# A change to a kernel

A Trainium2 kernel in raw Bass. Each change is traced through the code before it is run; then its result is given, and at the end why.

## The inputs

The reference program's inputs, by name, type and shape:

~~~text
x: float32 [3327, 256]
adj: float32 [3327, 3327]
L0_gnn_W1: float32 [256, 64]
L0_gnn_W2: float32 [64, 64]
L0_gnn_W3: float32 [256, 64]
L0_gnn_U1: float32 [2, 256, 256]
L0_gnn_U2: float32 [2, 256, 256]
L0_gnn_U3: float32 [2, 256, 256]
L0_gnn_gamma: float32 [256]
L0_gnn_beta: float32 [256]
L2_gnn_W: float32 [256]
L3_gnn_weight: float32 [256, 256]
L3_gnn_bias: float32 [256]
~~~

## The kernel

This version passes the check below. Parts that the changes do not touch are left out, as marked.

~~~python
# ... lines 1 to 3 stand in the diff
F32, F16, I32 = mybir.dt.float32, mybir.dt.float16, mybir.dt.int32
ALU = mybir.AluOpType
ACT = mybir.ActivationFunctionType
AX = mybir.AxisListType
P = 128
N = 3327
T = (N + P - 1) // P
NP = T * P
D = 256
DK = 64
HALF = T // 2
CH = HALF * P
LC = 512
NLC = (NP + LC - 1) // LC
STEPS = 2
LN_EPS = 1e-5
P_NUC = 0.9
SCALE_A = 256.0
SCALE_P = 4096.0
SCALE_U = 64.0
T_LOW, T_HIGH = 2.5e-5, 1.1
HALVINGS = (3, 4)
SECANTS = (0, 2)
# ... lines 27 to 35 stand in the diff
        def sb(name, shape, dt=F32):
            return ctx.enter_context(nc.sbuf_tensor(name, shape, dt))
        def sem(name):
            return ctx.enter_context(nc.semaphore(name))
        def dram(name, shape, dt):
            return nc.dram_tensor(name, shape, dt, kind="Internal").ap()
        dx_h = dram("dx_h", [NP, D], F16)
        dx_l = dram("dx_l", [NP, D], F16)
        d_h = dram("d_h", [NP, D], F32)
        d_y = dram("d_y", [NP, D], F32)
        m0h = sb("m0h", [P, T, D + 2], F16)
        m0l = sb("m0l", [P, T, D], F16)
        wide = sb("wide", [P, 4 * T * D // 2])
        fbh = wide[:, 0:T * D].bitcast(F16).rearrange("p (t c) -> p t c", t=T)
        fbl = wide[:, T * D:2 * T * D].bitcast(F16).rearrange("p (t c) -> p t c", t=T)
        xr = wide[:, 0:T * D].rearrange("p (t c) -> p t c", t=T)
        yr = wide[:, T * D:2 * T * D].rearrange("p (t c) -> p t c", t=T)
        csum = xr[:, :, D // 2:D]
        m1 = wide[:, T * D:2 * T * D].bitcast(F16).rearrange("p (s t c) -> p s t c", s=2, t=T)
        q_s = sb("q_s", [P, NP], F16)
        k_h = sb("k_h", [P, NP], F16)
        k_l = sb("k_l", [P, NP], F16)
        e = sb("e", [P, NP])
        xt_h = e[:, :].bitcast(F16).rearrange("p (d n) -> p d n", d=2)
        pb = sb("pb", [P, 2, NP], F16)
# ... lines 61 to 63 left out
        pt = sb("pt", [P, 2, T, P], F16)
        a32 = sb("a32", [P, 2, CH])
        a_h = sb("a_h", [P, 2, CH], F16)
        a_l = sb("a_l", [P, 2, CH], F16)
        dump = sb("dump", [P, NP], F16)
        u_h = sb("u_h", [P, 12, D], F16)
        u_l = sb("u_l", [P, 12, D], F16)
        ut = sb("ut", [P, 3, 2, 4, P], F16)
        r6h = sb("r6h", [P, 6 * D], F16)
        r6l = sb("r6l", [P, 6 * D], F16)
        r2h, r2l = r6h[:, 3 * D:6 * D], r6l[:, 3 * D:6 * D]
        stage = sb("stage", [P, 2, D + 2])
        wq_h = sb("wq_h", [P, 5, P], F16)
# ... lines 77 to 86 stand in the diff
        rrs = sb("rrs", [P, T])
        rcs = sb("rcs", [P, T])
        dis = sb("dis", [P, T])
        mean = sb("mean", [P, T, 2])
        rstd = sb("rstd", [P, T])
        bst = sb("bst", [P, 8])
        cand = sb("cand", [P, max(SEG) * 8])
        srt = sb("srt", [P, max(SORTED)])
# ... lines 95 to 101 stand in the diff
        hf = sb("hf", [P, 2])
        t2 = sb("t2", [P, 2])
        t3 = sb("t3", [P, 2])
        flag = sb("flag", [P, 32])
# ... lines 106 to 117 stand in the diff
        accs = [psum("acc0"), psum("acc1")]
        acc_p = psum("acc_p")
        acc_z = psum("acc_z")
        acc_x = psum("acc_x")
        tp = [accs[1][:, :].bitcast(F16), acc_x[:, :].bitcast(F16)]
        sp_steps = sem("sp_steps")
        x_in, w_in, u_in = sem("x_in"), sem("w_in"), sem("u_in")
        consts_made = sem("consts_made")
        wq_hi, wq_split, u_hi, u_lo = sem("wq_hi"), sem("wq_split"), sem("u_hi"), sem("u_lo")
        var_ready, std_ready = sem("var_ready"), sem("std_ready")
        relu_ready, m0_hi, m0_lo = sem("relu_ready"), sem("m0_hi"), sem("m0_lo")
        h_out = sem("h_out")
        m0_in = sem("m0_in")
        xt_ready, xt_hi, xt_lo = sem("xt_ready"), sem("xt_hi"), sem("xt_lo")
        tp_ready, tp_taken = sem("tp_ready"), sem("tp_taken")
# ... lines 133 to 139 stand in the diff
        hi_done, lo_done, col_done = sem("hi_done"), sem("lo_done"), sem("col_done")
        chunk_used = sem("chunk_used")
        s_taken = sem("s_taken")
        fb_made = sem("fb_made")
        xa_out = sem("xa_out")
        h_in, y_made, y_out = sem("h_in"), sem("y_made"), sem("y_out")
        r6_in, z_ready = sem("r6_in"), sem("z_ready")
        cnt_taken, root_ready = sem("cnt_taken"), sem("root_ready")
        op_made = sem("op_made")
        g_ready, g_made = sem("g_ready"), sem("g_made")
        row_made, row_out = sem("row_made"), sem("row_out")
# ... lines 151 to 171 left out
        w3_s = dump[:, 0:4 * D].bitcast(F32).rearrange("p (d c) -> p d c", d=2)
# ... lines 173 to 175 left out
        def _(sp):
            def load_a(pass_no, i, b):
                g = chunk(pass_no, i, b)
                src = adj_n if pass_no == 4 else adj_t
# ... lines 180 to 182 left out
                    dma_wait(sp, col_done, g - 1)
                elif pass_no == 1 and isinstance(i, int) and i == 0:
                    dma_wait(sp, col_done, 2 * T)
                sp.dma_start(a32[:, b, :], src[i, :, b, :]).then_inc(a_in[b], 16)
            sp.dma_start(xr, tiles(x)).then_inc(x_in, 16)
            w5 = wst.rearrange("p (a c) -> p a c", a=5)
            for dup in range(2):
                half = slice(dup * DK, (dup + 1) * DK)
                sp.dma_start(w5[:, 0:2, half], W1.rearrange("(d p) c -> p d c", p=P)).then_inc(w_in, 16)
# ... lines 192 to 199 stand in the diff
                    first = (3 * s + n) * 2 * D
                    sp.dma_start(ust[:, first:first + 2 * D].rearrange("p (d c) -> p d c", d=2),
                                 U[s].rearrange("(d p) c -> p d c", p=P)).then_inc(u_in, 16)
            for b in range(2):
                load_a(0, 0, b)
            dma_wait(sp, m0_lo, 1)
            sp.dma_start(tiles(d_h), xr).then_inc(h_out, 16)
            sp.dma_start(tiles(dx_h), m0h[:, :, 0:D]).then_inc(h_out, 16)
            sp.dma_start(tiles(dx_l), m0l[:, :, :]).then_inc(h_out, 16)
# ... lines 209 to 231 left out
            def hidden_in(i):
                dma_wait(sp, y_made, i)
                sp.dma_start(stage[:, 0, 0:D], rows(d_h, i)).then_inc(h_in, 16)
# ... lines 235 to 240 left out
            def y_rows_out(i):
                dma_wait(sp, y_made, i + 1)
                sp.dma_start(rows(d_y, i), stage[:, 1, 0:D]).then_inc(y_out, 16)
# ... lines 244 to 251 left out
                operands_before(i)
                y_rows_out(i - 1)
            step1(0)
            step1(1)
            with sp.Fori(2, T - 1) as i:
                step1(i)
            step1(T - 1)
            hidden_in(T - 1)
            y_rows_out(T - 1)
# ... lines 261 to 266 stand in the diff
            for pass_no in (2, 3, 4):
                def layer(i, pass_no=pass_no):
                    if not (pass_no == 4 and isinstance(i, int) and i == T - 1):
                        next_chunks(pass_no, i)
                    if not (isinstance(i, int) and i == 0):
                        if pass_no == 4:
                            result_out(i - 1)
                layer(0)
                layer(1)
                with sp.Fori(2, T - 1) as i:
                    layer(i)
                layer(T - 1)
            result_out(T - 1)
            dma_wait(sp, row_out, 16 * T)
        @block.gpsimd
        def _(pool):
# ... lines 283 to 292 stand in the diff
            pool.affine_select(out=ident[:, :], in_=ident[:, :], compare_op=ALU.not_equal, fill=SCALE_A,
                               base=0, pattern=[[-1, P]], channel_multiplier=1).then_inc(consts_made, 1)
            pool.wait_ge(h_out, 48)
            pool.memset(csum, 0.0)
            pool.drain()
            with pool.Fori(0, T) as i:
                for b in range(2):
                    half = slice(b * HALF, (b + 1) * HALF)
                    pool.wait_ge(a_in[b], 16 * (i + 1))
                    pool.tensor_tensor(csum[:, half, :], csum[:, half, :],
                                       a32[:, b, :].rearrange("p (t c) -> p t c", t=HALF),
                                       ALU.add).then_inc(col_done, 1)
        @block.scalar
        def _(act):
            def split_hi(pass_no, i, b):
                act.wait_ge(a_in[b], 16 * (T * pass_no + i + 1))
                wait(act, chunk_used, chunk(pass_no, i, b) - 1)
# ... lines 310 to 320 stand in the diff
            roots(1)
            operand_hi(1, xr)
            act.wait_ge(u_in, 16 * 6)
            act.activation(u_h[:, :, :].rearrange("p a c -> p (a c)"), ust, ACT.Copy, scale=SCALE_U).then_inc(u_hi, 1)
            def take_group(n, dst, width=8 * P):
                act.wait_ge(tp_ready, n[0] + 1)
                act.activation(dst, tp[n[1] % 2][:, 0:width], ACT.Copy).then_inc(tp_taken, 1)
            def take_weights(s, i):
                wait(act, attn_ready, s * T + i)
                flat = pt[:, :, :, :].rearrange("p s t c -> p (s t c)")
                for g in range(PG):
                    w = min(8 * P, 2 * NP - g * 8 * P)
# ... lines 333 to 344 left out
                        act.wait_ge(xt_ready, T * s + t + 1)
                        act.activation(xt_h[:, :, bass.ts(t, P)],
                                       accs[b][:, 0:2 * P].rearrange("p (d c) -> p d c", d=2),
                                       ACT.Copy).then_inc(xt_hi, 1)
            for s in range(STEPS):
                take_xt(s)
                if s == 0:
                    act.wait_ge(u_lo, 1)
                def scores(i, s=s):
# ... lines 354 to 359 stand in the diff
                        take_weights(s, i - 1)
                        if s == 1:
                            take_operands(i - 1)
                    for b in range(2):
                        cols = slice(b * CH, (b + 1) * CH)
                        act.wait_ge(kept_ready, 2 * (s * T + i) + b + 1)
                        act.activation(pb[:, 0, cols], e[:, cols], ACT.Copy, scale=SCALE_P).then_inc(ph_done, 1)
                scores(0)
# ... lines 368 to 374 left out
            roots(3)
            operand_hi(2, yr)
            act.wait_ge(var_ready, 4)
            act.activation(dis[:, :], rcs[:, :], ACT.Sqrt).then_inc(std_ready, 1)
            for pass_no in (2, 3, 4):
                def root(i, pass_no=pass_no):
                    if pass_no == 2:
                        act.wait_ge(cnt_taken, i + 1)
# ... lines 383 to 389 stand in the diff
                def layer(i, pass_no=pass_no):
                    split_hi(pass_no, i, 0)
                    if pass_no == 3 and not (isinstance(i, int) and i < 2):
                        take_hidden(i - 2)
                    split_hi(pass_no, i, 1)
                    root(i - 1)
                for b in range(2):
                    split_hi(pass_no, 0, b)
# ... lines 398 to 407 left out
        def _(v):
            def ts(*a, **k):
                return v.tensor_scalar(*a, **k)
            def split_lo(pass_no, i, b):
                g = chunk(pass_no, i, b)
                v.wait_ge(hi_done, g + 1)
                v.scalar_tensor_tensor(a_l[:, b, :], a32[:, b, :], SCALE_A, a_h[:, b, :],
                                       ALU.mult, ALU.subtract).then_inc(lo_done, 1)
            def statistics(t, src):
                v.bn_stats(bst[:, 0:6], src)
# ... lines 418 to 420 left out
                v.tensor_copy(mean[:, t, :], bst[:, 6:8])
            def batched_stats(src, n):
                with v.Fori(0, T) as t:
                    statistics(t, src[:, t, :])
                v.drain().then_inc(var_ready, 1)
                v.wait_ge(std_ready, n)
                v.reciprocal(rstd[:, :], rstd[:, :])
                v.drain()
            def apply(dst, src):
                with v.Fori(0, T) as t:
                    ts(dst[:, t, :], src[:, t, :], mean[:, t, 0:1], rstd[:, bass.ds(t, 1)], ALU.subtract, ALU.mult)
                v.drain()
            v.wait_ge(wq_hi, 1)
            v.scalar_tensor_tensor(w3_l[:, :, :], w3_s[:, :, :], SCALE_U, w3_h[:, :, :], ALU.mult, ALU.subtract)
            v.scalar_tensor_tensor(wq_l[:, :, :].rearrange("p a c -> p (a c)"), wst, SCALE_U,
                                   wq_h[:, :, :].rearrange("p a c -> p (a c)"), ALU.mult, ALU.subtract).then_inc(wq_split, 1)
            v.wait_ge(x_in, 16)
            batched_stats(xr, 1)
            apply(xr, xr)
            ts(wide[:, 0:T * D], wide[:, 0:T * D], 0.0, None, ALU.max).then_inc(relu_ready, 1)
            v.wait_ge(m0_hi, 1)
            v.tensor_tensor(m0l[:, :, :], xr, m0h[:, :, 0:D], ALU.subtract).then_inc(m0_lo, 1)
            v.wait_ge(u_hi, 1)
            v.scalar_tensor_tensor(u_l[:, :, :].rearrange("p a c -> p (a c)"), ust, SCALE_U,
                                   u_h[:, :, :].rearrange("p a c -> p (a c)"), ALU.mult, ALU.subtract).then_inc(u_lo, 1)
            v.wait_ge(h_out, 48)
            def projections(s):
                qh, ql = dump[0:DK, 0:LC], dump[0:DK, LC:2 * LC]
# ... lines 449 to 456 left out
                for c in range(NLC):
                    w = min(LC, NP - c * LC)
                    cols = slice(c * LC, c * LC + w)
                    n = 3 * (NLC * s + c)
# ... lines 461 to 463 left out
                    v.scalar_tensor_tensor(k_l[:, cols], acc_x[:, 0:w], 1 / SCALE_U, k_h[:, cols],
                                           ALU.mult, ALU.subtract).then_inc(prj_taken, 1)
# ... lines 466 to 468 left out
                    v.scalar_tensor_tensor(ql[:, 0:w], acc_z[0:DK, 0:w], 1 / SCALE_U, qh[:, 0:w],
                                           ALU.mult, ALU.subtract).then_inc(prj_taken, 1)
                    v.wait_ge(prj_ready, n + 3)
                    ts(q_s[:, cols], acc_p[:, 0:w], 1 / SCALE_U, None, ALU.mult)
                    v.drain()
                    v.scalar_tensor_tensor(q_s[DK:P, cols], acc_p[DK:P, 0:w], 1 / SCALE_U, q_s[DK:P, cols],
                                           ALU.mult, ALU.subtract).then_inc(prj_taken, 1)
            def take_logits(s, i):
                v.drain()
                for c in range(NLC):
                    w = min(LC, N - c * LC)
                    v.wait_ge(logit_ready, NLC * (s * T + i) + c + 1)
# ... lines 481 to 495 stand in the diff
                v.drain()
                v.tensor_tensor(lf[:, :], lf[:, :], t2[:, :], ALU.max)
# ... lines 498 to 504 stand in the diff
                v.reciprocal(col["wf"], col["wf"])
                v.tensor_tensor(col["w"], col["w"], lf[:, 1:2], ALU.subtract)
                v.drain()
                v.tensor_tensor(col["w"], col["w"], col["wf"], ALU.mult)
                v.drain()
                ts(col["w"], col["w"], 0.0 if ahead else 0.03, 1.0 if ahead else 0.97, ALU.max, ALU.min)
                v.drain()
# ... lines 512 to 524 stand in the diff
                v.tensor_copy(col["t"], hf[:, 0:1])
                mass_above(hf[:, 0:1], col["Ft"])
                v.tensor_tensor(col["q1"], col["c"], col["Ft"], ALU.subtract)
                v.reciprocal(col["inv"], col["t"])
                v.drain()
                v.tensor_tensor(col["q1"], col["q1"], col["inv"], ALU.mult)
                v.drain()
                ts(col["m"], col["q1"], 0.5, 1.0, ALU.max, ALU.add)
                v.drain()
            def drop_surplus():
                ts(dump[:, :], e[:, :], col["t"], None, ALU.is_equal)
                ts(col["inv"], col["t"], HALF_ULP, None, ALU.mult)
                v.drain()
                v.tensor_tensor(col["inv"], col["inv"], col["t"], ALU.add)
                v.tensor_tensor_scan(win[:, 0:NP], dump[:, :], dump[:, :], 0.0, ALU.add, ALU.max)
                v.drain()
                ts(win[:, 0:NP], win[:, 0:NP], col["m"], col["inv"], ALU.is_ge, ALU.mult)
                v.drain()
                v.scalar_tensor_tensor(dump[:, :], win[:, 0:NP], col["t"], e[:, :], ALU.max, ALU.is_le)
                v.drain()
            def find_threshold(s, i, midway=lambda: None):
# ... lines 546 to 577 stand in the diff
                v.drain()
                for g in range(nseg):
                    v.max(cand[:, 8 * g:8 * g + 8], win[:, g * segw:(g + 1) * segw])
                midway()
                v.tensor_tensor(ex[:, 0:1], col["Z"], col["gl"], ALU.subtract)
                v.drain()
                v.reduce_max(col["s8"], cand[:, 0:8 * nseg].rearrange("p (g k) -> p g k", k=8)[:, :, 7], AX.X)
                ts(col["unres"], ex[:, 0:1], col["c"], None, ALU.is_ge)
                v.drain()
                for r in range(nsort // 8):
                    v.max(srt[:, 8 * r:8 * r + 8], cand[:, 0:8 * nseg])
                    v.drain()
                    if r < nsort // 8 - 1:
# ... lines 591 to 597 stand in the diff
                v.drain()
                v.tensor_tensor(tmp[:, 0:nsort], pen[:, 0:nsort], top, ALU.add)
                v.tensor_tensor(col["unres"], col["unres"], col["g"], ALU.max)
                v.drain()
                v.tensor_reduce(col["t"], tmp[:, 0:nsort], AX.X, ALU.min)
                v.drain()
                ts(tmp[:, 0:nsort], tmp[:, 0:nsort], col["t"], None, ALU.is_equal, ALU.add, accum_out=col["m"])
                v.tensor_tensor(col["g2"], col["s8"], col["t"], ALU.is_ge)
                if s == 0:
                    ts(win[:, 0:nsort], top, col["t"], None, ALU.is_equal, ALU.add, accum_out=col["part"])
                    v.tensor_tensor(col["g"], srt[:, nsort - 1:nsort], col["t"], ALU.is_equal)
                v.drain()
                v.tensor_tensor(col["unres"], col["unres"], col["g2"], ALU.max)
                if s == 0:
                    v.tensor_tensor(col["part"], col["part"], col["m"], ALU.is_gt)
                v.drain()
                ts(col["m"], col["m"], 1.0, None, ALU.add)
                if s == 0:
                    v.tensor_tensor(col["part"], col["part"], col["g"], ALU.max)
                    v.drain()
                    v.scalar_tensor_tensor(flag[:, 0:1], col["unres"], 8192.0, col["part"], ALU.mult, ALU.add)
                else:
                    v.drain()
                    ts(flag[:, 0:1], col["unres"], 8192.0, None, ALU.mult)
# ... lines 622 to 624 left out
                v.reduce_max(col["cnt"], flag_t[:, :], AX.X)
                v.drain()
                v.tensor_copy(flag_i[:, :], col["cnt"])
# ... lines 628 to 630 left out
                if s == 0:
                    with v.If(worst > 8191):
                        exact_path()
                    with v.If(worst > 0):
                        drop_surplus()
                        v.tensor_tensor(e[:, :], dump[:, :], e[:, :], ALU.mult)
                        v.drain()
                    for b in range(2):
                        cols = slice(b * CH, (b + 1) * CH)
                        v.scalar_tensor_tensor(e[:, cols], e[:, cols], col["t"], e[:, cols], ALU.is_ge, ALU.mult,
                                               accum_out=zk[:, b:b + 1])
                        v.drain().then_inc(kept_ready, 1)
                else:
# ... lines 644 to 646 left out
                    for b in range(2):
                        cols = slice(b * CH, (b + 1) * CH)
                        v.scalar_tensor_tensor(e[:, cols], dump[:, cols], 1.0, e[:, cols], ALU.mult, ALU.mult,
                                               accum_out=zk[:, b:b + 1])
                        v.drain().then_inc(kept_ready, 1)
            def weights_lo(s, i):
                for b in range(2):
                    cols = slice(b * CH, (b + 1) * CH)
                    v.wait_ge(ph_done, 2 * (s * T + i) + b + 1)
                    v.scalar_tensor_tensor(pb[:, 1, cols], e[:, cols], SCALE_P, pb[:, 0, cols],
                                           ALU.mult, ALU.subtract).then_inc(pl_done, 1)
            def take_s(s, i):
# ... lines 659 to 661 left out
                if s == 0:
                    one = bass.ds(i, 1)
                    ts(col["deg"], acc[:, D:D + 1], SCALE_A * 1e-12, None, ALU.max)
                    v.drain()
                    v.reciprocal(rrs[:, one], col["deg"])
# ... lines 667 to 669 left out
                    v.scalar_tensor_tensor(fbl[:, i, 0:D], acc[:, 0:D], rrs[:, one], fbh[:, i, 0:D],
                                           ALU.mult, ALU.subtract).then_inc(s_taken, 1)
                else:
# ... lines 673 to 677 left out
                    v.scalar_tensor_tensor(r2l[:, 0:D], acc[:, 0:D], rrs[:, one], r2h[:, 0:D],
                                           ALU.mult, ALU.subtract)
                    v.scalar_tensor_tensor(r2l[:, D:2 * D], acc[:, D:2 * D], rcs[:, one], r2h[:, D:2 * D],
                                           ALU.mult, ALU.subtract).then_inc(s_taken, 1)
            def norm_factor():
                v.drain()
                v.tensor_tensor(col["Zk"], zk[:, 0:1], zk[:, 1:2], ALU.add)
                v.drain()
                ts(col["rz"], col["Zk"], SCALE_P, None, ALU.mult)
                v.drain()
                v.reciprocal(col["rz"], col["rz"])
                v.drain()
            def take_attention(s, i):
# ... lines 691 to 693 left out
                ts(r2h[:, 2 * D:3 * D], acc_p[:, 0:D], col["rz"], None, ALU.mult)
                v.drain()
                v.scalar_tensor_tensor(r2l[:, 2 * D:3 * D], acc_p[:, 0:D], col["rz"], r2h[:, 2 * D:3 * D],
                                       ALU.mult, ALU.subtract).then_inc(attn_taken, 1)
                v.drain()
            def take_z(i):
# ... lines 700 to 703 left out
                v.scalar_tensor_tensor(stage[:, 1, 0:D], acc_z[:, 0:D], 1 / SCALE_U, stage[:, 0, 0:D],
                                       ALU.mult, ALU.add).then_inc(y_made, 1)
            for s in range(STEPS):
                if s == 1:
                    v.wait_ge(col_done, 2 * T)
                    v.reduce_sum(colsum[:, :], csum, AX.X)
                    v.drain()
                    ts(rcs[:, :], colsum[:, :], 1.0, 1e-12, ALU.add, ALU.max)
# ... lines 712 to 716 left out
                    v.reciprocal(rstd[:, :], rrs[:, :])
                    v.drain()
                    v.tensor_tensor(rstd[:, :], rstd[:, :], rcs[:, :], ALU.mult)
                    v.drain()
                    with v.Fori(0, T) as i:
                        one = bass.ds(i, 1)
                        v.tensor_tensor(stage[:, 0, 0:D], fbh[:, i, 0:D], fbl[:, i, 0:D], ALU.add)
                        v.drain()
                        ts(fbh[:, i, D:2 * D], stage[:, 0, 0:D], rstd[:, one], None, ALU.mult)
                        v.drain()
                        v.scalar_tensor_tensor(fbl[:, i, D:2 * D], stage[:, 0, 0:D], rstd[:, one],
                                               fbh[:, i, D:2 * D], ALU.mult, ALU.subtract)
                        v.drain()
                    v.drain().then_inc(fb_made, 1)
# ... lines 731 to 742 stand in the diff
                weights_lo(s, 0)
                take_s(s, 0)
                def tile(i, s=s):
                    head(i)
                    find_threshold(s, i, lambda: take_attention(s, i - 1))
                    norm_factor()
                    weights_lo(s, i)
                    if s == 1:
                        take_z(i - 1)
                    take_s(s, i)
                tile(1)
                with v.Fori(2, T) as i:
                    tile(i)
# ... lines 756 to 767 stand in the diff
            batched_stats(xr, 3)
            apply(yr, xr)
            flat = wide[:, T * D:2 * T * D]
            ts(flat, flat, 0.0, None, ALU.max).then_inc(relu_ready, 1)
            v.wait_ge(m0_hi, 2)
            v.tensor_tensor(m0l[:, :, :], yr, m0h[:, :, 0:D], ALU.subtract).then_inc(m0_lo, 1)
            v.reciprocal(rcs[:, :], colsum[:, :]).then_inc(var_ready, 1)
            v.wait_ge(std_ready, 4)
            for pass_no in (2, 3, 4):
# ... lines 777 to 781 left out
                def take(i, pass_no=pass_no):
                    v.drain()
                    v.wait_ge(chunk_used, chunk(pass_no, i, 1) + 1)
                    if pass_no == 2:
                        v.tensor_copy(stage[:, 1, 0:D + 1], accs[1][:, 0:D + 1])
                        v.tensor_copy(stage[:, 0, 0:D + 1], accs[0][:, 0:D + 1]).then_inc(s_taken, 1)
                        v.drain().then_inc(cnt_taken, 1)
                    elif pass_no == 3:
                        v.scalar_tensor_tensor(xr[:, i, :], accs[0][:, 0:D], 1 / SCALE_A, xr[:, i, :],
                                               ALU.mult, ALU.add).then_inc(s_taken, 1)
                    else:
                        ts(stage[:, 0, 0:D], accs[0][:, 0:D], dis[:, bass.ds(i, 1)], 1 / SCALE_A, ALU.mult,
                           ALU.mult).then_inc(s_taken, 1)
                    v.drain()
# ... lines 796 to 802 stand in the diff
                    if pass_no == 2:
                        v.wait_ge(root_ready, i + 1)
                        ts(col["cnt"], col["cnt"], 1e-12, None, ALU.max)
                        v.drain()
                        v.reciprocal(col["inv"], col["cnt"])
                        v.drain()
                        ts(col["inv"], col["inv"], SCALE_A, None, ALU.mult)
                        v.drain()
                        v.scalar_tensor_tensor(stage[:, 0, 0:D + 1], stage[:, 1, 0:D + 1], col["inv"],
                                               stage[:, 0, 0:D + 1], ALU.mult, ALU.add)
                        v.drain()
                        v.reciprocal(col["deg"], stage[:, 0, D:D + 1])
                        v.drain()
                        v.scalar_tensor_tensor(xr[:, i, :], stage[:, 0, 0:D], col["deg"], xr[:, i, :],
                                               ALU.mult, ALU.add)
                        v.drain()
                    v.bn_stats(bst[:, 0:6], xr[:, i, :])
                    v.drain()
                    v.bn_aggr(mean[:, 0, :], bst[:, 0:6])
                    v.drain().then_inc(var_ready, 1)
                    v.wait_ge(std_ready, 4 + T * (pass_no - 2) + i + 1)
                    v.reciprocal(col["inv"], rstd[:, 0:1])
                    v.drain()
# ... lines 826 to 832 stand in the diff
                        v.drain()
                        v.tensor_tensor(m1[:, 1, i, :], stage[:, 1, 0:D], m1[:, 0, i, :],
                                        ALU.subtract).then_inc(op_made, 1)
                    else:
                        wait(v, tp_ready, LAST_GROUP + i)
                        ts(r2h[:, 0:D], stage[:, 1, 0:D], 0.0, None, ALU.max)
                        v.drain()
                        v.scalar_tensor_tensor(r2l[:, 0:D], stage[:, 1, 0:D], 0.0, r2h[:, 0:D],
                                               ALU.max, ALU.subtract).then_inc(op_made, 1)
                def weighted(i):
                    v.drain()
                    v.wait_ge(g_ready, i + 1)
                    ts(stage[:, 1, 0:D], acc_x[:, 0:D], dis[:, bass.ds(i, 1)], 1 / SCALE_U, ALU.mult, ALU.mult)
                    v.drain()
                    v.tensor_copy(m0h[:, i, 0:D], stage[:, 1, 0:D])
                    v.drain()
                    v.tensor_tensor(m0l[:, i, :], stage[:, 1, 0:D], m0h[:, i, 0:D], ALU.subtract)
# ... lines 850 to 869 left out
        def _(pe):
# ... lines 871 to 875 left out
            def projections(s):
# ... lines 877 to 880 left out
                def transposed(t, b):
                    wait(pe, xt_hi, T * s + t - 1)
                    wait(pe, xt_lo, T * s + t - 1)
                    for bank, src in ((accs[b], m0h), (lg[b], m0l)):
                        for d in range(2):
                            last = mm(bank[:, d * P:(d + 1) * P], src[:, t, d * P:(d + 1) * P], unit[:, :],
# ... lines 887 to 895 left out
                for c in range(NLC):
                    w = min(LC, NP - c * LC)
                    cols = slice(c * LC, c * LC + w)
                    n = 3 * (NLC * s + c)
# ... lines 900 to 909 left out
                    three(acc_p[:, 0:w], wq_h[0:DK, 4, :], wq_l[0:DK, 4, :], dump[0:DK, 0:w],
                          dump[0:DK, LC:LC + w], True, True).then_inc(prj_ready, 1)
            def logits(s, i):
                for c in range(NLC):
                    w = min(LC, N - c * LC)
                    n = NLC * (s * T + i) + c
                    if c < 3:
                        wait(pe, logit_taken, NLC * (s * T + i))
# ... lines 918 to 939 left out
            def adjacency(pass_no, i):
# ... lines 941 to 948 left out
                for b in range(2):
# ... lines 950 to 952 left out
                    for k in range(HALF):
# ... lines 954 to 963 left out
                        narrow = width if pass_no == 1 else D
                        final = kt == T - 1
                        mm(acc[:, 0:width], wh, mh, start=(pass_no > 1 and kt == 0), stop=False)
                        mm(acc[:, 0:narrow], wh, ml, start=False, stop=False)
# ... lines 968 to 973 left out
            def u_products(i):
                pe.wait_ge(r6_in, 64 * (i + 1))
                pe.wait_ge(attn_taken, T + i + 1)
                for g in range(UG):
                    start_group(group(1, i, g, True), g)
                    for n, src in enumerate((r6h, r6l)):
                        for j in range(4):
                            last = pe.transpose(tp[g % 2][:, (4 * n + j) * P:(4 * n + j + 1) * P],
                                                src[:, (4 * g + j) * P:(4 * g + j + 1) * P], unit[:, :])
# ... lines 983 to 990 left out
            for s in range(STEPS):
                projections(s)
                pe.wait_ge(prj_taken, 3 * NLC * (s + 1))
# ... lines 994 to 1013 left out
            def weight_product(i):
                pe.wait_ge(op_made, T + i + 1)
                start_group(LAST_GROUP + i, 0)
                for n, src in enumerate((r2h, r2l)):
                    for j in range(2):
                        last = pe.transpose(tp[0][:, (2 * n + j) * P:(2 * n + j + 1) * P],
                                            src[:, j * P:(j + 1) * P], unit[:, :])
# ... lines 1021 to 1046 left out
_INS = ["x", "adj_t", "adj_n", "W1", "W2", "W3", "U1", "U2", "U3", "gamma", "beta", "wl2", "wl3", "bias"]
def kernel(**inputs):
    import numpy as np
    import concourse.bacc as bacc
    from concourse.bass_utils import run_bass_kernel_spmd
    adj, x = np.asarray(inputs["adj"]), np.asarray(inputs["x"])
    adj_p = np.eye(NP, dtype=adj.dtype)
    adj_p[:N, :N] = adj
    x_p = np.concatenate([x, np.repeat(x[-1:], NP - N, axis=0)])
    blocks = adj_p.reshape(T, P, T, P)
    arrays = {
        "x": x_p,
        "adj_t": np.ascontiguousarray(blocks.transpose(0, 3, 2, 1)).reshape(T, P, 2, CH),
        "adj_n": np.ascontiguousarray(blocks.transpose(2, 1, 0, 3)).reshape(T, P, 2, CH),
    }
    for name, key in (("W1", "L0_gnn_W1"), ("W2", "L0_gnn_W2"), ("W3", "L0_gnn_W3"), ("U1", "L0_gnn_U1"),
                      ("U2", "L0_gnn_U2"), ("U3", "L0_gnn_U3"), ("gamma", "L0_gnn_gamma"),
                      ("beta", "L0_gnn_beta"), ("wl2", "L2_gnn_W"), ("wl3", "L3_gnn_weight"),
                      ("bias", "L3_gnn_bias")):
# ... lines 1066 to 1068 left out
    out = nc.dram_tensor("out", (NP, D), F32, kind="ExternalOutput").ap()
    graph_kernel(nc, *args, out)
    r = run_bass_kernel_spmd(nc, [{n: arrays[n] for n in _INS}], core_ids=[0])
    return r.results[0]["out"][:N]
~~~

## The check

Each version is built for the chip and then run in the instruction-level simulator with its race detector on. The run must end, and the outputs must be finite and agree with the reference within bounds. A version can fail by a data race, a semaphore race, a deadlock, NaN or inf, wrong values, a read of memory that it has not written, or a refusal by the build. The simulator fills memory that was never written with NaN and refuses most reads of bytes that still belong to an earlier tile.

## Change 1, to the kernel above

~~~diff
--- before.py
+++ after.py
@@ -1,3 +1,4 @@
+import math
 from contextlib import ExitStack
 import concourse.bass as bass
 from concourse import mybir
@@ -27,9 +28,10 @@
 AHEAD = (14.0, 26.0)
 SEG = (13, 26)
 SORTED = (32, 64)
-EXACT = 28
+EXACT = 44
 HALF_ULP = 1.001 * 2.0 ** -24
-BIG = 1e5
+SCALE_E = 2.0 ** 15
+BIG = 1e9
 def graph_kernel(nc, x, adj_t, adj_n, W1, W2, W3, U1, U2, U3, gamma, beta, wl2, wl3, bias, out):
     ctx = ExitStack()
     with ctx:
@@ -77,10 +79,9 @@
         wq_l = sb("wq_l", [P, 5, P], F16)
         w3_h = sb("w3_h", [P, 2, D], F16)
         w3_l = sb("w3_l", [P, 2, D], F16)
-        gam = sb("gam", [P, D])
-        bet = sb("bet", [P, D])
-        w2r = sb("w2r", [P, D])
-        bia = sb("bia", [P, D])
+        rowc = sb("rowc", [P, 4, D])
+        gam, bet, w2r, bia = (rowc[:, n, :] for n in range(4))
+        unread = rowc[:, :, :].rearrange("p n c -> p (n c)").bitcast(F16)[:, 0:CH]
         ident = sb("ident", [P, P], F16)
         unit = sb("unit", [P, P], F16)
         colsum = sb("colsum", [P, T])
@@ -95,7 +96,12 @@
         ex = sb("ex", [P, max(SORTED) + 1])
         pen = sb("pen", [P, max(SORTED)])
         tmp = sb("tmp", [P, max(SORTED)])
-        ones = sb("ones", [P, max(SORTED)])
+        hist = sb("hist", [P, 2, 6])
+        side = sb("side", [P, 2, 6])
+        h2 = sb("h2", [P, 2, 6])
+        h3 = sb("h3", [P, 2, 6])
+        sums = sb("sums", [P, 2, 2])
+        parts = sb("parts", [P, 2])
         mf = sb("mf", [P, 2])
         gg = sb("gg", [P, 2])
         lf = sb("lf", [P, 2])
@@ -106,12 +112,12 @@
         flag_t = sb("flag_t", [P, 32])
         flag_i = sb("flag_i", [P, 1], I32)
         cmx = sb("cmx", [P, 8])
-        sc = sb("sc", [P, 24])
-        zk = sb("zk", [P, 2])
+        sc = sb("sc", [P, 28])
         col = {n: sc[:, i:i + 1] for i, n in enumerate(
-            "negmax Z c g s8 t Ft part unres q1 Zk rz g2 negt gl cnt deg inv w wd wf m".split())}
+            "negmax Z c g s8 t Ft part unres q1 Zk rz g2 eps gl cnt deg inv w wd wf m negmax16 Z16 c16".split())}
+        zk = sc[:, 26:28]
         mid, mass = mf[:, 0:1], mf[:, 1:2]
-        eps = sb("eps", [P, 1])
+        eps = col["eps"]
         def psum(name, cols=LC):
             return ctx.enter_context(nc.psum_tensor(name, [P, cols], F32))
         lg = [psum(f"lg{i}") for i in range(3)]
@@ -133,7 +139,7 @@
         pt_made = sem("pt_made")
         prj_ready, prj_taken = sem("prj_ready"), sem("prj_taken")
         logit_ready, logit_taken = sem("logit_ready"), sem("logit_taken")
-        negmax_ready, exp_done = sem("negmax_ready"), sem("exp_done")
+        negmax_ready, exp16_done, exp_done = sem("negmax_ready"), sem("exp16_done"), sem("exp_done")
         kept_ready, ph_done, pl_done = sem("kept_ready"), sem("ph_done"), sem("pl_done")
         attn_ready, attn_taken = sem("attn_ready"), sem("attn_taken")
         a_in = [sem("a_in0"), sem("a_in1")]
@@ -192,8 +198,6 @@
                 sp.dma_start(w5[:, 2:4, half], W3.rearrange("(d p) c -> p d c", p=P)).then_inc(w_in, 16)
                 sp.dma_start(w5[0:DK, 4, half], W2).then_inc(w_in, 16)
                 sp.dma_start(w5[DK:P, 4, half], W2).then_inc(w_in, 16)
-            for dst, src in ((gam, gamma), (bet, beta), (w2r, wl2), (bia, bias)):
-                sp.dma_start(dst[:, :], src.partition_broadcast(P)).then_inc(w_in, 16)
             sp.dma_start(w3_s[:, :, :], wl3.rearrange("(d p) c -> p d c", p=P)).then_inc(w_in, 16)
             for s in range(STEPS):
                 for n, U in enumerate((U1, U2, U3)):
@@ -261,6 +265,8 @@
             dma_wait(sp, y_out, 16 * T)
             sp.dma_start(xr, tiles(x)).then_inc(x_in, 16)
             sp.dma_start(yr, tiles(d_y)).then_inc(x_in, 16)
+            for dst, src in ((gam, gamma), (bet, beta), (w2r, wl2), (bia, bias)):
+                sp.dma_start(dst, src.partition_broadcast(P)).then_inc(x_in, 16)
             def result_out(i):
                 dma_wait(sp, row_made, i + 1)
                 sp.dma_start(rows(out, i), xr[:, i, :]).then_inc(row_out, 16)
@@ -283,10 +289,9 @@
             pool.memset(ident[:, :], 0.0)
             pool.memset(unit[:, :], 0.0)
             pool.memset(m0h[:, :, D:D + 2], 1.0)
-            pool.memset(ones[:, :], 1.0)
             pool.memset(flag[:, :], 0.0)
             pool.memset(pen[:, :], 0.0)
-            pool.memset(eps[:, :], LN_EPS)
+            pool.memset(eps, LN_EPS)
             pool.drain()
             pool.affine_select(out=unit[:, :], in_=unit[:, :], compare_op=ALU.not_equal, fill=1.0,
                                base=0, pattern=[[-1, P]], channel_multiplier=1)
@@ -310,11 +315,11 @@
                 act.activation(a_h[:, b, :], a32[:, b, :], ACT.Copy, scale=SCALE_A).then_inc(hi_done, 1)
             def roots(n):
                 act.wait_ge(var_ready, n)
-                act.activation(rstd[:, :], mean[:, :, 1], ACT.Sqrt, bias=eps[:, 0:1]).then_inc(std_ready, 1)
+                act.activation(rstd[:, :], mean[:, :, 1], ACT.Sqrt, bias=eps).then_inc(std_ready, 1)
             def operand_hi(n, src):
                 act.wait_ge(relu_ready, n)
                 act.activation(m0h[:, :, 0:D], src, ACT.Copy).then_inc(m0_hi, 1)
-            act.wait_ge(w_in, 16 * 13)
+            act.wait_ge(w_in, 16 * 9)
             act.activation(wq_h[:, :, :].rearrange("p a c -> p (a c)"), wst, ACT.Copy, scale=SCALE_U)
             act.activation(w3_h[:, :, :], w3_s[:, :, :], ACT.Copy, scale=SCALE_U).then_inc(wq_hi, 1)
             act.wait_ge(consts_made, 1)
@@ -354,6 +359,8 @@
                     for b in range(2):
                         split_hi(s, i, b)
                     act.wait_ge(negmax_ready, s * T + i + 1)
+                    act.activation(dump[:, 0:N], e[:, 0:N], ACT.Exp, bias=col["negmax16"],
+                                   accum_out=col["Z16"]).then_inc(exp16_done, 1)
                     act.activation(e[:, 0:N], e[:, 0:N], ACT.Exp, bias=col["negmax"],
                                    accum_out=col["Z"]).then_inc(exp_done, 1)
                     if not (isinstance(i, int) and i == 0):
@@ -383,7 +390,7 @@
                         act.activation(col["cnt"], stage[:, 1, D:D + 1], ACT.Sqrt).then_inc(root_ready, 1)
                     if pass_no < 4:
                         act.wait_ge(var_ready, 4 + T * (pass_no - 2) + i + 1)
-                        act.activation(rstd[:, 0:1], mean[:, 0, 1:2], ACT.Sqrt, bias=eps[:, 0:1]).then_inc(std_ready, 1)
+                        act.activation(rstd[:, 0:1], mean[:, 0, 1:2], ACT.Sqrt, bias=eps).then_inc(std_ready, 1)
                 def take_hidden(i):
                     wait(act, g_ready, i)
                     take_group((LAST_GROUP + i, 0), ut[:, 0, 0, :, :].rearrange("p b c -> p (b c)"), 4 * P)
@@ -481,15 +488,26 @@
                     ts(e[:, c * LC:c * LC + w], lg[c % 3][:, 0:w], 1.0, None, ALU.mult, ALU.max,
                        accum_out=cmx[:, c:c + 1]).then_inc(logit_taken, 1)
                 v.drain()
-                v.reduce_max(col["negmax"], cmx[:, 0:NLC], AX.X)
-                v.drain()
-                ts(col["negmax"], col["negmax"], -1.0, None, ALU.mult).then_inc(negmax_ready, 1)
+                v.reduce_max(col["wd"], cmx[:, 0:NLC], AX.X)
+                v.drain()
+                ts(col["negmax"], col["wd"], -1.0, None, ALU.mult)
+                ts(col["negmax16"], col["wd"], -1.0, math.log(SCALE_E), ALU.mult, ALU.add).then_inc(negmax_ready, 1)
             def mass_above(t, dst):
                 v.scalar_tensor_tensor(dump[:, 0:N], e[:, 0:N], t, e[:, 0:N], ALU.is_gt, ALU.mult, accum_out=dst)
                 v.drain()
-            def compare():
-                ts(gg[:, 0:1], mass, col["c"], None, ALU.is_ge)
-                ts(gg[:, 1:2], mass, col["c"], None, ALU.is_lt)
+            def mass_above_16(t, dst):
+                for b in range(2):
+                    half = dump[:, b * CH:(b + 1) * CH]
+                    ts(unread, half, t, None, ALU.max, ALU.add, accum_out=sums[:, 0, b:b + 1])
+                    ts(unread, half, t, None, ALU.is_le, ALU.add, accum_out=sums[:, 1, b:b + 1])
+                v.drain()
+                v.scalar_tensor_tensor(parts[:, :], sums[:, 1, :], t, sums[:, 0, :], ALU.mult, ALU.subtract)
+                v.drain()
+                v.scalar_tensor_tensor(dst, parts[:, 0:1], -1.0, parts[:, 1:2], ALU.mult, ALU.subtract)
+                v.drain()
+            def compare(c):
+                ts(gg[:, 0:1], mass, c, None, ALU.is_ge)
+                ts(gg[:, 1:2], mass, c, None, ALU.is_lt)
             def narrow():
                 v.tensor_tensor(t2[:, :], gg[:, :], mf[:, :], ALU.mult)
                 v.scalar_tensor_tensor(t3[:, :], gg[:, :], BIG, mf[:, :], ALU.mult, ALU.add)
@@ -498,7 +516,7 @@
                 v.tensor_tensor(hf[:, :], hf[:, :], t3[:, :], ALU.min)
             def interpolate(ahead):
                 v.drain()
-                v.scalar_tensor_tensor(col["w"], lf[:, 0:1], -ahead, col["c"], ALU.mult, ALU.add)
+                v.scalar_tensor_tensor(col["w"], lf[:, 0:1], -ahead, col["c16"], ALU.mult, ALU.add)
                 v.tensor_tensor(col["wf"], hf[:, 1:2], lf[:, 1:2], ALU.subtract)
                 v.tensor_tensor(col["wd"], lf[:, 0:1], hf[:, 0:1], ALU.subtract)
                 v.drain()
@@ -512,13 +530,16 @@
                 v.scalar_tensor_tensor(mid, col["w"], col["wd"], hf[:, 0:1], ALU.mult, ALU.add)
                 v.drain()
             def exact_path():
+                v.memset(lf[:, 0:1], T_LOW)
+                v.memset(hf[:, 0:1], T_HIGH)
+                v.drain()
                 with v.Fori(0, EXACT):
                     v.tensor_tensor(mid, lf[:, 0:1], hf[:, 0:1], ALU.add)
                     v.drain()
                     ts(mid, mid, 0.5, None, ALU.mult)
                     v.drain()
                     mass_above(mid, mass)
-                    compare()
+                    compare(col["c"])
                     v.drain()
                     narrow()
                     v.drain()
@@ -546,32 +567,43 @@
                 nseg, nsort = SEG[s], SORTED[s]
                 segw = NP // nseg
                 ratio = [(T_HIGH / T_LOW) ** (0.5 ** (k + 1)) for k in range(HALVINGS[s])]
-                ts(col["c"], col["Z"], P_NUC, None, ALU.mult)
-                v.memset(mid, T_LOW * ratio[0])
-                v.memset(lf[:, 0:1], T_LOW)
-                v.memset(lf[:, 1:2], 0.0)
-                v.memset(hf[:, 0:1], T_HIGH)
-                v.tensor_copy(hf[:, 1:2], col["Z"])
-                v.drain()
-                for k in range(HALVINGS[s]):
-                    mass_above(mid, mass)
-                    compare()
-                    v.drain()
-                    narrow()
-                    v.drain()
-                    if k < HALVINGS[s] - 1:
-                        up, down = ratio[k + 1], ratio[k + 1] / ratio[k]
-                        ts(col["g"], gg[:, 0:1], up - down, down, ALU.mult, ALU.add)
-                        v.drain()
-                        v.tensor_tensor(mid, mid, col["g"], ALU.mult)
-                        v.drain()
+                K = HALVINGS[s] + 2
+                v.memset(hist[:, 0, 0:1], T_LOW * SCALE_E)
+                v.memset(hist[:, 0, 1:2], T_HIGH * SCALE_E)
+                v.memset(hist[:, 1, 1:2], 0.0)
+                v.memset(hist[:, 0, 2:3], T_LOW * SCALE_E * ratio[0])
+                v.drain()
+                v.wait_ge(exp16_done, s * T + i + 1)
+                ts(col["c16"], col["Z16"], P_NUC, None, ALU.mult)
+                v.tensor_copy(hist[:, 1, 0:1], col["Z16"])
+                for k in range(2, K):
+                    mass_above_16(hist[:, 0, k:k + 1], hist[:, 1, k:k + 1])
+                    if k < K - 1:
+                        up, down = ratio[k - 1], ratio[k - 1] / ratio[k - 2]
+                        ts(col["g"], hist[:, 1, k:k + 1], col["c16"], up - down, ALU.is_ge, ALU.mult)
+                        v.drain()
+                        v.scalar_tensor_tensor(hist[:, 0, k + 1:k + 2], col["g"], down, hist[:, 0, k:k + 1],
+                                               ALU.add, ALU.mult)
+                        v.drain()
+                ts(side[:, 0, 0:K], hist[:, 1, 0:K], col["c16"], None, ALU.is_ge)
+                ts(side[:, 1, 0:K], hist[:, 1, 0:K], col["c16"], None, ALU.is_lt)
+                v.drain()
+                v.tensor_tensor(h2[:, :, 0:K], side[:, :, 0:K], hist[:, :, 0:K], ALU.mult)
+                v.scalar_tensor_tensor(h3[:, :, 0:K], side[:, :, 0:K], BIG, hist[:, :, 0:K], ALU.mult, ALU.add)
+                v.drain()
+                v.tensor_reduce(lf[:, :], h2[:, :, 0:K], AX.X, ALU.max)
+                v.tensor_reduce(hf[:, :], h3[:, :, 0:K], AX.X, ALU.min)
                 for k in range(SECANTS[s]):
                     interpolate(0.0)
-                    mass_above(mid, mass)
-                    compare()
+                    mass_above_16(mid, mass)
+                    compare(col["c16"])
                     v.drain()
                     narrow()
                 interpolate(AHEAD[s])
+                ts(mid, mid, 1 / SCALE_E, None, ALU.mult)
+                v.drain()
+                v.wait_ge(exp_done, s * T + i + 1)
+                ts(col["c"], col["Z"], P_NUC, None, ALU.mult)
                 wait(v, pt_made, s * T + i)
                 v.scalar_tensor_tensor(win[:, 0:NP], e[:, :], mid, e[:, :], ALU.is_le, ALU.mult,
                                        accum_out=col["gl"])
@@ -591,7 +623,7 @@
                         v.match_replace(cand[:, 0:8 * nseg], srt[:, 8 * r:8 * r + 8], cand[:, 0:8 * nseg], -1.0)
                         v.drain()
                 top = srt[:, 0:nsort]
-                v.tensor_tensor_scan(ex[:, 1:nsort + 1], ones[:, 0:nsort], top, ex[:, 0:1], ALU.mult, ALU.add)
+                v.tensor_tensor_scan(ex[:, 1:nsort + 1], top, top, ex[:, 0:1], ALU.add, ALU.max)
                 v.drain()
                 ts(pen[:, 1:nsort], ex[:, 1:nsort], col["c"], 8.0, ALU.is_ge, ALU.mult)
                 ts(col["g"], ex[:, nsort:nsort + 1], col["c"], None, ALU.is_lt)
@@ -731,12 +763,12 @@
                 projections(s)
                 v.wait_ge(prj_ready, 3 * NLC * (s + 1))
                 v.memset(e[:, N:NP], 0.0)
+                v.memset(dump[:, N:NP], 0.0)
                 def head(i, s=s):
                     take_logits(s, i)
                     for b in range(2):
                         split_lo(s, i, b)
                     v.drain()
-                    v.wait_ge(exp_done, s * T + i + 1)
                 head(0)
                 find_threshold(s, 0)
                 norm_factor()
@@ -756,12 +788,12 @@
                 take_attention(s, T - 1)
                 if s == 1:
                     take_z(T - 1)
-            v.wait_ge(x_in, 48)
+            v.wait_ge(x_in, 16 * 7)
             batched_stats(yr, 2)
             apply(yr, yr)
-            v.tensor_tensor(yr, yr, gam[:, None, :].broadcast_to([P, T, D]), ALU.mult)
+            v.tensor_tensor(yr, yr, rowc[:, 0:1, :].broadcast_to([P, T, D]), ALU.mult)
             v.drain()
-            v.tensor_tensor(yr, yr, bet[:, None, :].broadcast_to([P, T, D]), ALU.add)
+            v.tensor_tensor(yr, yr, rowc[:, 1:2, :].broadcast_to([P, T, D]), ALU.add)
             v.drain()
             v.tensor_tensor(xr, xr, yr, ALU.add)
             v.drain()
@@ -796,7 +828,7 @@
                 def finish(i, pass_no=pass_no):
                     v.drain()
                     if pass_no == 4:
-                        v.tensor_tensor(xr[:, i, :], xr[:, i, :], bia[:, :], ALU.add)
+                        v.tensor_tensor(xr[:, i, :], xr[:, i, :], bia, ALU.add)
                         v.drain()
                         v.tensor_tensor(xr[:, i, :], xr[:, i, :], stage[:, 0, 0:D], ALU.add).then_inc(row_made, 1)
                         return
@@ -826,7 +858,7 @@
                     ts(stage[:, 1, 0:D], xr[:, i, :], mean[:, 0, 0:1], col["inv"], ALU.subtract, ALU.mult)
                     v.drain()
                     if pass_no == 2:
-                        v.scalar_tensor_tensor(stage[:, 1, 0:D], stage[:, 1, 0:D], 0.0, w2r[:, :],
+                        v.scalar_tensor_tensor(stage[:, 1, 0:D], stage[:, 1, 0:D], 0.0, w2r,
                                                ALU.max, ALU.mult)
                         v.drain()
                         v.tensor_copy(m1[:, 0, i, :], stage[:, 1, 0:D])
~~~

### Trace

1. The diff, in order:
   - Imports `math`; `EXACT` 28 to 44; `SCALE_E` = 32768; `BIG` 1e5 to 1e9.
   - `gam, bet, w2r, bia` become slices of `rowc`; `unread` is an fp16 view of `rowc`.
   - `ones` goes; `hist, side, h2, h3, sums, parts` come.
   - `sc` grows to 28 columns and holds `zk` and `eps`; semaphore `exp16_done` is added.
   - SP: the four row loads move from `w_in` to `x_in`, after `y_out`. Pool: memsets follow the names.
   - ACT: the `w_in` wait is 16*9; a second Exp goes from `e` to `dump` in fp16.
   - DVE: `negmax16`, `mass_above_16`, `compare(c)`, a new bracket search, `exact_path` resets, a scan without `ones`, the `exp_done` wait moved, a memset of `dump[:, N:NP]`, an `x_in` wait of 16*7.

2. Sizes. T = 26, NP = 3328, CH = 1664, NLC = 7. `rowc` has 4*256 fp32 = 2048 fp16 slots, so `[:, 0:CH]` fits. There are 25 names in `col`: indices 0 to 24, `eps` at 13, `negmax16` 22, `Z16` 23, `c16` 24. `zk` is 26:28. Nothing overlaps.

3. Space is tight. Printed SBUF tensors per partition, before: the large ones through `unit` total 209016 bytes, and the small ones bring it to 212340. After: minus `ones` 256, `eps` 4, `zk` 8; plus `hist..h3` 192, `sums` 16, `parts` 8, `sc` 16: 212304. Rounding each tensor to 32 bytes gives 212768 before and 212800 after. The Trainium skill's SBUF page gives about 208 KiB usable, 212992. Both forms fit. Lines 61 to 63 are left out, but `win` waits on `pt_made`, which suggests a view of an existing buffer.

4. Do the DMA counts agree? `w_in`: per dup W1, W3, W2, W2 make 4, twice 8, plus `w3_s` makes 9. The wait 16*9 is the full count. `x_in`: 16 first, then `xr`, `yr` and four rows, so 7*16 = 112, matching `v.wait_ge(x_in, 16 * 7)`. The early wait of 16 cannot be met by later loads, since these follow `dma_wait(sp, y_out, 16 * T)`.

5. Can the `rowc` loads race with `unread`? DVE writes `unread` inside `find_threshold`; the last such write is in step 1, tile 25. After it come many drains, then `take_z(T - 1)` with `y_made`. SP sends `y_rows_out(T - 1)` only after `y_made` 26, then waits for `y_out`. The loads come later still. `w2r` and `bia` are read by DVE after the 112 wait. Ordered.

6. `dump` gets a new writer, ACT. Earlier readers include PE in `projections` (`dump[0:DK, ...]`), closed by `v.wait_ge(prj_ready, 3 * NLC * (s + 1))` before `head`, and DVE's own mask work of the previous tile. ACT's write waits for `negmax_ready` s*T+i+1, issued by DVE after both. For s=0, i=0 the value is 1; s=1, i=0 gives 27; s=1, i=25 gives 52. Between that increment and `v.wait_ge(exp16_done, ...)` DVE runs `split_lo` and memsets of `hist`, none on `dump`. Closed.

7. Is column 3327 of `dump` ever unwritten? `v.memset(dump[:, N:NP], 0.0)` precedes `head(0)` in each step. `projections` touches only columns 0 to 1023. `drop_surplus` writes all of `dump`, leaving `max(win, t) <= e`, which is 0 at the pad since e = 0 and t > 0. `mass_above` stops at N. So it stays 0.

8. `e` and `col["Z"]` with `exp_done` moved: DVE now runs the search while ACT rewrites `e`. The search reads `dump`, `hist`, `lf`, `hf`, `c16`, `mf`; no `e`, no `Z`. `v.wait_ge(exp_done, ...)` stands before `col["c"]` and before the `win` instruction. ACT reads `e` for the fp16 copy and then rewrites it in place in the next instruction, with no wait or drain between. `negmax` is written by the op before the one that increments, as `w3_l` is before `wq_split`, and DVE is FIFO.

9. Arithmetic of `mass_above_16`. The sum of max(x, t) equals mass above t plus t*count(x <= t). `parts` = t*count - sum, the negated mass; `dst` = -parts0 - parts1, the mass. The zero pad adds t to both and cancels. fp16 range: the largest value is 32768, below the fp16 ceiling; Z16 is at most about 1.09e8, below `BIG`. If `max` rounds t to fp16, only the bracket moves slightly; the exact `e` decides afterwards, and step 0 and step 1 keep their flags.

10. Are back-to-back writes to `unread` without a drain a race? All four are on DVE, and nothing reads them until the much later DMA reload. The Trainium skill's DVE page warns about a same-engine read after a write; here only write follows write in one in-order pipe, and `sums` is read after `v.drain()`. No reader sees the order.

11. The search by hand, s = 0: K = 5, k = 2, 3, 4. At k = 2, up = ratio[1], down = ratio[1]/ratio[0], the same as before; k = 3 uses ratio[2]. For s = 1: K = 6, k up to 5, last index ratio[3], and HALVINGS is 4. `hist` has 6 columns, enough. `hist[1, 0]` and `c16` are written before the first drain inside `mass_above_16` and read after it. Columns 0 to K-1 of `hist` are all written. `h2` gives the largest threshold with mass >= c and the largest mass < c; `h3` gives the smallest counterparts. These match `narrow`. Since Z16 >= c16 > 0, `hf1 - lf1` is positive, so no division by zero. The reduces are drained by `interpolate`'s first line.

12. Scales. `interpolate` uses `lf`, `hf`, `c16`, all scaled; then `ts(mid, mid, 1 / SCALE_E, ...)` follows a drain and `win` reads after a drain. `exact_path` resets both thresholds unscaled and compares with `col["c"]`; stale masses in column 1 do not enter the threshold. 1.1/2^44 is 6e-14, below the fp32 spacing at 2.5e-5.

13. Scan: (top + state) max top. With state >= 0 this is the plain running sum; a slightly negative start from rounding is only lifted. `top` is nonnegative, with 104 and 208 candidates for 32 and 64 places. `eps` is set by Pool before `consts_made`, for which ACT waits.

14. Weighing. The riskiest new access is ACT's write of `dump` while DVE proceeds, closed by `negmax_ready` and `exp16_done`; next is the `rowc` sharing, closed by the `y_made`, `y_out`, `x_in` chain. What remains is tight space and hidden lines. The forecast is that the version passes.

Verdict before the run: it passes the check (chance of passing: 83 in 100).

### Result

The version failed with a data race.

~~~text
RaceCondition: Single-core race (core 0)
WRITE(rowc) without proper synchronization with prior op WRITE(rowc) which is DVE instruction #199, but this WRITE is only synchronized with DVE instructions through #196.
Prior Instruction I-1233 : DVE TensorScalarPtr out=[dt.float16@rowc_set:[[2048, 128], [1, 1664]], dt.float32@sums_set:[[4, 128], [1, 1]]] in=[dt.float16@dump_set:[[3328, 128], [1, 1664]], dt.float32@hist_set+2:[[12, 128], [1, 1]]] op0=AluOpType.max reverse0=False op1=AluOpType.add reverse1=False apply_transpose=False is_tensor_scalar_addr=False is_scalar_tensor_tensor=False is_tensor_tensor_scan=False negate_second_output=False 
Current Instruction I-1234 : DVE TensorScalarPtr out=[dt.float16@rowc_set:[[2048, 128], [1, 1664]], dt.float32@sums_set+2:[[4, 128], [1, 1]]] in=[dt.float16@dump_set:[[3328, 128], [1, 1664]], dt.float32@hist_set+2:[[12, 128], [1, 1]]] op0=AluOpType.is_le reverse0=False op1=AluOpType.add reverse1=False apply_transpose=False is_tensor_scalar_addr=False is_scalar_tensor_tensor=False is_tensor_tensor_scan=False negate_second_output=False 
~~~

## Trying a fix

The message names two DVE writes of `rowc`. I-1233, DVE #199, is the `ALU.max` line of `mass_above_16` for b=0: it sums into `sums_set` with threshold `hist_set+2`, so k=2. I-1234 is the `ALU.is_le` line, summing into `sums_set+2`. Both put 1664 fp16 elements at the start of `rowc` through `unread`. #196 fits the drain before the `c16` product (#197) and the copy into `hist` (#198), so nothing covers #199. Step 10 wrongly took queue order as enough for write after write. The change's shared `unread` set this off, and the same slip recurs from b=0 to b=1 and within b=1. Each write needs a drain before the next one. Separate outputs would need 3328 bytes each, far more than is free, so drains in the loop fit.

~~~diff
--- before.py
+++ after.py
@@ -500,6 +500,7 @@
                     half = dump[:, b * CH:(b + 1) * CH]
                     ts(unread, half, t, None, ALU.max, ALU.add, accum_out=sums[:, 0, b:b + 1])
+                    v.drain()
                     ts(unread, half, t, None, ALU.is_le, ALU.add, accum_out=sums[:, 1, b:b + 1])
-                v.drain()
+                    v.drain()
                 v.scalar_tensor_tensor(parts[:, :], sums[:, 1, :], t, sums[:, 0, :], ALU.mult, ALU.subtract)
                 v.drain()
~~~

All four writes of `unread` in a call are now followed by a drain, and the last drain also covers the reads of `sums`. Later calls start after further drains. No semaphore count or buffer size changes. The remaining risk is a second fault that the early stop hid, such as the rewrite of `e` on ACT right after the fp16 Exp, the `rowc` reload, or accuracy of the fp16 search. The printed waits and drains cover those, apart from the rewrite of `e` on ACT, so a pass is likely. Chance of passing: 85 in 100.

The patched version passed the check.

The run confirms that a drain after each write to `unread` removes the fault; the patched version was not run on a chip. The patch cures it with real order, at the price of three more drains in each call, and keeps the change whole. The try's judgement of the free space counts nothing for lines 61 to 63, which are left out. The forecast's "The printed waits and drains cover those" goes too far: waits and drains order accesses, and accuracy rested on the run's comparison with the reference.

## Why change 1 failed

The rule comes from the message: on DVE, a second write to the same bytes needs the first to be known complete, even if nobody reads them. Before the change no throwaway output in the printed code was shared in this way: `mass_above` wrote `dump` once and then drained.

On a chip the printed code shows no harm from this overlap. The bytes of `unread` are never read before the four DMAs rewrite them, and the needed results go to separate columns of `sums`, read after a drain. Only the checker objects; a chip was not run.

The trace in hindsight. Step 10 went wrong. It put the exact question, "Are back-to-back writes to `unread` without a drain a race?", and closed it with "here only write follows write in one in-order pipe". It took issue order for completion order, and took the lack of a reader as proof that the checker would be content.

The printed code pointed the other way. The write of `q_s[:, cols]` is drained before `q_s[DK:P, cols]` is rewritten, though that one is also a read. The removed search never wrote the same bytes of a scratch buffer twice between drains.

Step 14 then ranked the sharing of `rowc` second among the risks, but only for the DMA reload, whose order through `y_made`, `y_out` and `x_in` does hold. The byte totals of step 3 (212340 before, 212304 after) and the counts of step 4 recount correctly.

To carry over. When a raw kernel gains a throwaway output for `accum_out` work, list the consecutive writes to that scratch on the engine and look for a drain or wait between each two, because this checker reports write after write even when the data is never read.
